# A change to a kernel

A Trainium2 kernel in Tile for eight cores. Each change is traced through the code before it is run; then its result is given, and at the end why.

## The inputs

From the reference program:

~~~python
kernel_name = 'mk_macaron_d1_jaxref_r2_d80416'
_drawn_inputs = setup_float32
def setup_float32(seed: int=0):
    np.random.seed(seed)
    _w = jnp.asarray
    def _L0_attn_setup():
        import jax, jax.numpy as jnp
        import numpy as np
        BSZ, T, D, N, R = (2, 1024, 1024, 16, 128)
        key = jax.random.key(0)
        ks = jax.random.split(key, 5)
        x = jax.random.normal(ks[0], (BSZ, T, D), dtype=jnp.float32)
        W_xproj = jax.random.normal(ks[1], (R + 2 * N, D), dtype=jnp.float32) * 0.02
        W_dt = jax.random.normal(ks[2], (D, R), dtype=jnp.float32) * 0.02
        b_dt = jnp.exp(jax.random.uniform(ks[3], (D,), minval=np.log(0.001), maxval=np.log(0.1)).astype(jnp.float32))
        A_log = jax.random.normal(ks[4], (D, N), dtype=jnp.float32) * 0.01
        D_param = jnp.ones((D,), dtype=jnp.float32)
        return {'x': x, 'W_xproj': W_xproj, 'W_dt': W_dt, 'b_dt': b_dt, 'A_log': A_log, 'D_param': D_param}
    _L0_attn_in = _L0_attn_setup()
    def _L0_ffn_setup():
        import jax, jax.numpy as jnp
        import numpy as np
        TOPK = 4
        key = jax.random.key(0)
        k_x, k_a, k_b, k_w, k_bias = jax.random.split(key, 5)
        b, s, h, j, a, r = (4, 1024, 1024, 1024, 64, 16)
        x = jax.random.normal(k_x, (b, s, h), dtype=jnp.float32)
        A = jax.random.normal(k_a, (a, r, h), dtype=jnp.float32) * 0.02
        B = jax.random.normal(k_b, (a, j, r), dtype=jnp.float32) * 0.02
        W = jax.random.normal(k_w, (j, h), dtype=jnp.float32) * 0.02
        bias = jax.random.normal(k_bias, (j,), dtype=jnp.float32) * 0.02
        return {'x': x, 'A': A, 'B': B, 'W': W, 'bias': bias}
    _L0_ffn_in = _L0_ffn_setup()
    _d = {'L0_attn_x': _L0_attn_in['x'], 'L0_attn_W_xproj': _L0_attn_in['W_xproj'], 'L0_attn_W_dt': _L0_attn_in['W_dt'], 'L0_attn_b_dt': _L0_attn_in['b_dt'], 'L0_attn_A_log': _L0_attn_in['A_log'], 'L0_attn_D_param': _L0_attn_in['D_param'], 'L0_ffn_A': _L0_ffn_in['A'], 'L0_ffn_B': _L0_ffn_in['B'], 'L0_ffn_W': _L0_ffn_in['W'], 'L0_ffn_bias': _L0_ffn_in['bias']}
    _x0 = _d['L0_attn_x']
    _d['L0_attn_x'] = jax.random.normal(jax.random.fold_in(jax.random.key(0), 1), (2, 2048, 1024), dtype=_x0.dtype)
    del _x0
    return _d
def setup_float32(seed=0):
    import zlib
    import numpy as np
    out = dict(_drawn_inputs(seed))
    spreads = {'L0_attn_D_param': (1.0, 0.2)}
    factors = {'L0_attn_b_dt': 5.578, 'L0_attn_A_log': 8.0, 'L0_ffn_A': 3.11, 'L0_ffn_bias': 3.66}
    for name, (base, spread) in spreads.items():
        noise = np.random.default_rng([zlib.crc32(name.encode()), seed]).standard_normal(out[name].shape)
        drawn = base * np.exp(spread * noise) if base else spread * noise
        out[name] = jnp.asarray(drawn.astype(out[name].dtype))
    for name, factor in factors.items():
        out[name] = (out[name] * factor).astype(out[name].dtype)
    return out
def setup_inputs():
    return {k: jnp.asarray(v).astype(jnp.bfloat16) for k, v in setup_float32(0).items()}
~~~

## The kernel

This version passes the check below. Parts that the changes do not touch are left out, as marked.

~~~python
# ... lines 1 to 4 stand in the diff
ALU = mybir.AluOpType
AX = mybir.AxisListType
P = 128
D = 1024
KB = D // P
T = 2048
NS = 16
NE = 64
NR = 16
NCORE = 8
CH = 512
# ... lines 16 to 21 stand in the diff
    whole = ("core_a", "core_b", "hbm")
    return {
        "L0_attn_W_dt": (quarter, None),
        "L0_attn_b_dt": (quarter,),
        "L0_attn_A_log": (quarter, None),
        "L0_attn_D_param": (quarter,),
        "L0_ffn_A": (whole, None, None),
        "L0_ffn_W": (whole, None),
# ... lines 30 to 72 stand in the diff
        self.steps = []
    def op(self, eng, cost, prio, fn, **_):
        self.steps.append(fn)
    def run(self):
        for token in ORDER.split():
            if token[-1] in "avg":
                yield self.steps[int(token[:-1])], ({"a": "ACT", "v": "DVE", "g": "POOL"}[token[-1]],)
            else:
                yield self.steps[int(token)], ()
def kernel(tc, ins, outs):
    nc = tc.nc
    out = outs[0]
    x = ins["L0_attn_x"]
    pid = nc.sync.partition_id()
    with (
        tc.tile_pool(name="const", bufs=1) as const,
        tc.tile_pool(name="dram", bufs=2, space=bass.MemoryType.DRAM) as dram,
        tc.tile_pool(name="pffn", bufs=2, space=bass.MemoryType.PSUM) as pffn,
        tc.tile_pool(name="pbu", bufs=2, space=bass.MemoryType.PSUM) as pbu,
        tc.tile_pool(name="py", bufs=2, space=bass.MemoryType.PSUM) as py,
        tc.tile_pool(name="xres", bufs=2) as xres,
        tc.tile_pool(name="ffn", bufs=2) as ffn,
        tc.tile_pool(name="x1p", bufs=4) as x1p,
        tc.tile_pool(name="exch", bufs=2) as exch,
        tc.tile_pool(name="scan", bufs=2) as scan,
    ):
        def load_x(c):
            xt = xres.tile([P, D], BF, name="xin")
            for b in range(2):
                nc.sync.dma_start(
                    out=xt[b * TI:(b + 1) * TI, :],
                    in_=x[b, bass.ds(c * CH + pid * TI, TI), :],
                )
            return xt
        AT = const.tile([P, NCORE, KB, P], BF, name="AT")
        WT = const.tile([P, NCORE, KB, P], BF, name="WT")
        BT = const.tile([P, NCORE, KB, P], BF, name="BT")
        WxT = const.tile([P, KB, 160], BF, name="WxT")
        WdtT = const.tile([P, 2, P], BF, name="WdtT")
        ident = const.tile([P, P], BF, name="ident")
        ident2 = const.tile([P, P], BF, name="ident2")
        bias0 = const.tile([P, D], BF, name="bias0")
        row0 = const.tile([P, P], BF, name="row0")
        Aneg = const.tile([P, 2, NS], F32, name="Aneg")
        bdt = const.tile([P, 2], F32, name="bdt")
        diagD = const.tile([P, 2, P], BF, name="diagD")
        mhalf = const.tile([P, 1], F32, name="mhalf")
        dAs = [const.tile([P, 4, CH], F32, name=f"dA{i}") for i in range(2)]
        def stage():
            t = scan.tile([P, NCORE, 4, TI], BF, name="Cbc", bufs=4)
            return t[:].rearrange("p R n i -> p (R n i)")
        AW, Braw, own01, own2x = stage(), stage(), stage(), stage()
        zeros = const.tile([P, 512], BF, name="zeros")
        nc.vector.memset(zeros[:], 0.0)
        Araw, Wraw = AW[:, 0:D], AW[:, D:2 * D]
        owns = [t.rearrange("p (k m) -> p k m", m=P) for t in (own01[:, 0:D], own01[:, D:2 * D], own2x[:, 0:D])]
        Wx0 = own2x[:, D:2 * D]
        nc.sync.dma_start(out=Araw, in_=ins["L0_ffn_A"].rearrange("a r h -> (a r) h"))
        nc.sync.dma_start(out=Wraw, in_=ins["L0_ffn_W"][:, :])
        xin = {0: load_x(0)}
        Bf = ins["L0_ffn_B"].rearrange("a j r -> a (j r)")
        nc.sync.dma_start(out=Braw[0:NE, :], in_=Bf)
        nc.sync.dma_start(out=Braw[NE:P, 0:P * NR - 1], in_=Bf[:, 1:])
        nc.vector.memset(bias0[:], 0.0)
        Wx1 = const.tile([32, D], BF, name="Wx1")
        Wd = const.tile([P, 2, P], BF, name="Wd")
        small = const.tile([P, 2, NS + 2], BF, name="small")
        nc.sync.dma_start(out=Wx0, in_=ins["L0_attn_W_xproj"][0:P, :])
        nc.sync.dma_start(out=Wx1[:], in_=ins["L0_attn_W_xproj"][P:160, :])
        nc.sync.dma_start(out=Wd[:], in_=ins["L0_attn_W_dt"].rearrange("(c p) r -> p c r", p=P))
        nc.sync.dma_start(out=small[:, :, 0:NS], in_=ins["L0_attn_A_log"].rearrange("(c p) n -> p c n", p=P))
        nc.sync.dma_start(out=small[:, :, NS], in_=ins["L0_attn_b_dt"].rearrange("(c p) -> p c", p=P))
        nc.sync.dma_start(out=small[:, :, NS + 1], in_=ins["L0_attn_D_param"].rearrange("(c p) -> p c", p=P))
        nc.sync.dma_start(out=bias0[0:1, :], in_=ins["L0_ffn_bias"][None, :])
        xin[1] = load_x(1)
        nc.gpsimd.memset(ident[:], 1.0)
        nc.gpsimd.affine_select(
            out=ident[:], in_=ident[:], pattern=[[1, P]], compare_op=ALU.is_equal,
            fill=0.0, base=0, channel_multiplier=-1,
        )
# ... lines 153 to 158 left out
        env = {}
        pl = Recorder()
        add = pl.op
        V, A, E, G, N = "DVE", "ACT", "PE", "POOL", "NET"
        def tile(key, pool, shape, dt, name, **kw):
            env[key] = pool.tile(shape, dt, name=name, **kw)
            return env[key]
# ... lines 166 to 169 left out
        def tp_tile(key, fast, shape, dt=BF):
            return tile(key, pbu if fast else pffn, shape, dt, "bu" if fast else "acc")
        def transposes(u, ktp, ksrc, get, prio, fast, w=()):
# ... lines 173 to 183 left out
        def layernorm(u, src, prio, fast, seq=(), tfast=None):
# ... lines 185 to 187 left out
            def small(key):
                tile(("mv", u), ffn, [P, 2], F32, "mvar", bufs=3)
                tile(("rstd", u), ffn, [P, 1], F32, "rstd", bufs=3)
                tile(("nm", u), ffn, [P, 1], F32, "nm", bufs=3)
# ... lines 192 to 203 left out
            else:
                def s1():
                    small(u)
                    tile(kx, ffn, [P, D], BF, "xn", bufs=1)
# ... lines 208 to 220 left out
            def norm():
                if fast:
                    tile(kx, ffn, [P, D], BF, "xn", bufs=1)
# ... lines 224 to 228 left out
        def copy_halves(key, dkey, mk, prio, fast, post=()):
# ... lines 230 to 241 left out
        def ffn_ops(u, src, dst, mkdst, dalloc, prio, dp, fast, after=()):
# ... lines 243 to 248 left out
            copy_halves(ktp, kxT, lambda: tile(kxT, ffn, [P, KB, P], BF, "xT", bufs=1), nx(), fast, [("xT", kxT)])
            ksq, kvs, kn2 = ("sq", u), ("vsb", u), ("n2", u)
            vsh = {}
            for s in range(2):
                kv = ("vec", u, s)
                hr = slice(s * 8, (s + 1) * 8)
                def vec(k0, s=s, kv=kv):
                    if k0 == 0:
                        tile(kv, pffn, [P, 512], F32, "acc")
                    for k in range(k0, k0 + 4):
                        rhs = AT[:, :, k, s * 64:(s + 1) * 64].rearrange("p R (r a) -> p r R a", r=8)
# ... lines 260 to 263 left out
                def sqf(s=s, kv=kv, hr=hr):
                    if s == 0:
                        tile(ksq, ffn, [P, NR, NE], F32, "sq", bufs=1)
                        tile(kvs, ffn, [P, NR, NE], BF, "vsb", bufs=1)
# ... lines 268 to 286 left out
            def vsum(rs):
                if rs.start == 0:
                    env["mvec", u] = ffn.tile([P, NR, NE], BF, name="mvec", bufs=1)
# ... lines 290 to 294 left out
            def rvf(e, rs):
                if rs.start == 0:
                    tile(krv, ffn, [P, NR, NE], BF, "rv", bufs=1)
# ... lines 298 to 345 left out
            copy_halves(ktp2, krT, lambda: tile(krT, ffn, [P, KB, P], BF, "rvT", bufs=1), step[0], fast, [("rvT", krT)])
# ... lines 347 to 368 left out
        def first(c, prio, dp, fast=False, after=()):
# ... lines 370 to 380 left out
            def pay(b, e):
                if b == 0:
                    tile(kpay, exch, [P, 4, 2, PAY], BF, "pay", bufs=1)
                for bb in range(2):
                    q = slice(2 * b, 2 * b + 2)
                    cp(e,
                        env[kpay][:, q, bb, 0:2 * TI].rearrange("p q (c i) -> p q c i", c=2),
                        env["half", ktp][b][:, :, bb * TI:(bb + 1) * TI].rearrange("p (q c) i -> p q c i", c=2))
# ... lines 389 to 391 left out
            def proj(j):
# ... lines 393 to 396 left out
                for k in range(KB):
                    q, cc = divmod(k, 2)
                    nc.tensor.matmul(env["z", c][j], WxT[:, k, off:off + P], env[kpay][:, q, :, cc * TI:(cc + 1) * TI],
# ... lines 400 to 403 left out
            def rest(j, e):
                zz = env["z", c][j].rearrange("p (b i) -> p b i", b=2)
                if j == 0:
                    cp(e, env[kpay][:, :, :, 2 * TI:], zz.unsqueeze(1).to_broadcast([P, 4, 2, TI]))
                else:
                    tile(kb, exch, [P, 4, 2, TI], BF, "bcs", bufs=1)
                    cp(e,
                        env[kb][96:128], zz[96:128].unsqueeze(1).to_broadcast([32, 4, 2, TI]))
            add(A if fast else (A, V), 0.48 if fast else (0.48, 0.6), p, lambda e=A: rest(0, e), r=[kpz, (kpz, 0)], w=[kpay])
            add(V if fast else (A, V), 0.6 if fast else (0.48, 0.6), p, lambda e=V: rest(1, e), r=[kpz, (kpz, 1)], w=[kb], alloc=[("bcs", kb)])
            def send():
                U = tile(kU, exch, [P, NCORE, PAY], BF, "U", bufs=3)
                bcd = tile(("bcd", c), dram, [NCORE, 32, TI], BF, "bcd", bufs=NCH)
                with tc.collective(replica_groups=GROUPS, shared_outs=[U[:], bcd[:]], sems=2, stream=f"x{c}") as cc:
                    n1 = cc.remote_dma_broadcast_einops(
                        bcd[:], env[kb][96:128].rearrange("p q b f -> p (q b) f"), remote_sem=cc.sems[1],
                        rearrange="R p S f -> S R p f")
                    n0 = cc.remote_dma_broadcast_einops(
                        U[:], env[kpay][:].rearrange("p q b f -> p (q b) f"), remote_sem=cc.sems[0],
                        rearrange="R p S f -> S p R f")
                    cc.wait_inc(cc.sems[0], n0, acquire=[U[:]])
                    cc.wait_inc(cc.sems[1], n1, acquire=[bcd[:]])
# ... lines 426 to 429 left out
        def prep(c, p, dp, fast=False):
            kU, kBT, kpz, kd, kdx = ("U", c), ("BTt", c), ("dpz", c), ("delta", c), ("dx", c)
            def ldB():
                BTt = tile(kBT, scan, [NS, NCORE, TI], BF, "BTt")
                nc.sync.dma_start(out=BTt[:], in_=env["bcd", c][:, 0:NS, :].rearrange("R n i -> n R i"))
            add(N, 0, p, ldB, r=[("bcd", c)], w=[kBT], lat=2.2)
            def dproj(ch):
                if ch == 0:
                    tile(kpz, pbu, [P, 2, CH], F32, "bu")
                nc.tensor.matmul(env[kpz][:, ch, :], WdtT[:, ch, :], env[kU][:, :, 2 * TI:], start=True, stop=True)
# ... lines 440 to 442 left out
            def sp(chs):
                if chs[0] == 0:
                    tile(kd, scan, [P, 2, CH], F32, "delta")
# ... lines 446 to 455 left out
            if c > 0:
                def dec():
                    d = tile(kdd, scan, [P, 2, NS], F32, "dec")
                    for ch in range(2):
                        nc.scalar.activation(d[:, ch, :], Aneg[:, ch, :], ACT.Exp, scale=env[kd][:, ch, 0:1])
                    tile(("inc", c), scan, [P, 2, NS], BF, "inc")
                add(A, 0.4, p, dec, tbl=1, r=[kd], w=[kdd])
            kb, kBt = ("tpb", c), ("Bt", c)
            def trB():
                t = tp_tile(kb, fast, [P, 4, NS])
                f = env[kBT][:].rearrange("n R i -> n (R i)")
# ... lines 467 to 469 left out
            def cpB(e=V):
                tile(kBt, scan, [P, 4, NS], F32, "Bt")
# ... lines 472 to 474 left out
            def mul(e, ch):
                if ch == 0:
                    tile(kdx, scan, [P, 2, CH], BF, "dx", bufs=1)
                (nc.vector if e == V else nc.gpsimd).tensor_tensor(
                    env[kdx][:, ch, :].rearrange("p (R i) -> p R i", R=NCORE),
                    env[kd][:, ch, :].rearrange("p (R i) -> p R i", R=NCORE),
                    env[kU][:, :, ch * TI:(ch + 1) * TI], ALU.mult)
# ... lines 482 to 487 left out
            def cpD(ch, e):
                if ch == 0:
                    tile(kdT, scan, [P, 2, 4, P], BF, "dxT")
# ... lines 491 to 500 left out
        def load_group(c, g, p):
            n0 = 4 * g
            kC, kD = ("Cbc", c, g), ("diagB", c, g)
            def ldC():
                Cbc = tile(kC, scan, [P, NCORE, 4, TI], BF, "Cbc", bufs=4)
                nc.sync.dma_start(
                    out=Cbc[:].rearrange("p R n i -> p R (n i)"),
                    in_=env["bcd", c][:, NS + n0:NS + n0 + 4, :].rearrange("R n i -> R (n i)").unsqueeze(0)
                    .to_broadcast([P, NCORE, 4 * TI]))
            add("CDMA", 1.6, p, ldC, r=[("bcd", c)], w=[kC], alloc=[("Cbc", kC)], lat=2.2)
            def dg(tb, e):
                if tb == 0:
                    tile(kD, scan, [P, 4, 4, P], BF, "diagB", bufs=3)
# ... lines 514 to 527 left out
        def main(c, p0, dp):
# ... lines 529 to 537 left out
            for g in range(4):
                for ch in range(2):
                    ky = ("yp", c, ch)
                    for pr in (2 * g, 2 * g + 1):
                        idx = 4 * g + 2 * ch + pr % 2
                        n0, p = 2 * pr, p0 + idx * dp
                        if ch == 0 and pr % 2 == 0:
# ... lines 545 to 550 left out
                            elif c + 1 < NCH:
                                load_group(c + 1, g - 2, p + 1)
                        kC, kD = ("Cbc", c, g), ("diagB", c, g)
# ... lines 554 to 560 left out
                        add(A, 1.23, p, exps, tbl=1, r=[kd, (kd, ch), "Aneg"], w=[kA])
                        def bu(ch=ch, n0=n0, kbu=kbu, kD=kD):
                            t = tile(kbu, pbu, [P, 2, CH], F32, "bu")
                            for j in range(2):
                                for tb in range(4):
                                    nc.tensor.matmul(t[:, j, tb * P:(tb + 1) * P], env[kdT][:, ch, tb, :],
                                                     env[kD][:, tb, (n0 + j) % 4, :], start=True, stop=(tb > 0 or c == 0))
                                    if tb == 0 and c > 0:
                                        nc.tensor.matmul(t[:, j, 0:1], ident[:], env["inc", c][:, ch, n0 + j:n0 + j + 1],
                                                         start=False, stop=True)
                        add(E, 0.45, p - 3 * dp, bu, r=[kdT, (kdT, ch), kD] + [(kD, tb) for tb in range(4)] + ([("inc", c, ch, g)] if c else []), w=[kbu, "buseq"], alloc=[("pbu", kbu)])
                        def sc(dA=dA, kbu=kbu, kh=kh, khc=khc):
                            tile(khc, scan, [P, 2, CH], BF, "hc", bufs=4)
                            h = tile(kh, scan, [P, 2, CH], BF, "h", bufs=4)
                            nc.vector.tensor_tensor_scan(
                                h[:].rearrange("p j t -> p (j t)"), dA.rearrange("p j t -> p (j t)"),
                                env[kbu][:].rearrange("p j t -> p (j t)"), 0.0, ALU.mult, ALU.add)
                        add(V, 2.2, p, sc, r=[kA, kbu], w=[kh, khc], alloc=[("h", kh), ("hc", khc)])
                        if c + 1 < NCH:
                            def keep(e, ch=ch, n0=n0, kh=kh):
                                if ch == 0 and n0 == 0:
                                    tile(kst, scan, [P, 2, NS], F32, "hstate")
                                cp(e, env[kst][:, ch, n0:n0 + 2], env[kh][:, :, CH - 1])
                            first_st = idx == 0
                            add((A, V), (0.1, 0.08), p + 2 * dp, keep, r=[kh] + ([] if first_st else [kst]), w=[(kst, ch, g)] + ([kst] if first_st else []),
                                alloc=[("st", kst)] if first_st else [])
                        def cm(e, j, n0=n0, kh=kh, khc=khc, kC=kC):
                            (nc.vector if e == V else nc.gpsimd).tensor_tensor(
                                env[khc][:, j, :].rearrange("p (R i) -> p R i", R=NCORE),
                                env[kh][:, j, :].rearrange("p (R i) -> p R i", R=NCORE),
                                env[kC][:, :, (n0 + j) % 4, :], ALU.mult)
                        for j in range(2):
                            last = c == NCH - 1 and idx == 15
                            add((V,) if last else (G, V), (0.34,) if last else (1.11, 0.34), p + 0.5, lambda e, j=j, cm=cm: cm(e, j), r=[kh, kC],
                                w=[(khc, j)])
                        def ysum(n0=n0, khc=khc, ky=ky, ch=ch):
                            if n0 == 0:
                                tile(ky, py, [P, CH], F32, "yp")
                                nc.tensor.matmul(env[ky][:], diagD[:, ch, :], env["U", c][:, :, ch * TI:(ch + 1) * TI],
                                                 start=True, stop=False)
                            for j in range(2):
                                nc.tensor.matmul(env[ky][:], ident[:], env[khc][:, j, :], start=False, stop=(n0 + j == NS - 1))
                        add(E, 0.45, p, ysum, r=[khc, (khc, 0), (khc, 1), ("U", c), "WdtT"], w=[ky] + (["last"] if c == NCH - 1 and idx == 15 else []), alloc=[("yp", ky)] if pr == 0 else [])
            for ch in range(2):
                ky = ("yp", c, ch)
                p = p0 + (14 + ch) * dp
                kyp = ("ypay", c, ch)
                def yev(e, ky=ky, kyp=kyp, ch=ch):
                    tile(kyp, exch, [P, NCORE, TI], BF, f"ypay{ch}", bufs=1)
                    cp(e, env[kyp][:], env[ky][:].rearrange("p (S i) -> p S i", S=NCORE))
                add((A, V), (0.48, 0.6), p, yev, r=[ky], w=[kyp, ("yslot", ch)])
                def ysend(kyp=kyp, ch=ch):
                    yr = tile(("yr", c, ch), exch, [P, NCORE, TI], BF, f"yr{ch}")
                    with tc.collective(replica_groups=GROUPS, shared_outs=[yr[:]], sems=1, stream=f"y{c}{ch}") as cc:
                        ni = cc.remote_dma_broadcast_einops(yr[:], env[kyp][:], remote_sem=cc.sems[0],
                                                            rearrange="R p S f -> S p R f")
                        cc.wait_inc(cc.sems[0], ni, acquire=[yr[:]])
                add(N, 0, p, ysend, r=[kyp, ("yslot", ch)], w=[("yr", c, ch)], lat=2.8)
        def second(c, p, dp, fast=False, after=()):
            kx2, kx3 = ("x2", c), ("x3", c)
            ka = [("yacc", c, s) for s in range(2)]
            for s in range(2):
                def ya(s=s):
                    acc = tile(ka[s], pffn, [P, 512], F32, "acc")
                    nc.tensor.matmul(acc[:], ident[:], env["x1", c][:, s * 512:(s + 1) * 512], start=True, stop=False)
                    for k in range(4):
                        kk = s * 4 + k
                        nc.tensor.matmul(acc[:, k * P:(k + 1) * P],
                                         env["yr", c, kk % 2][:].rearrange("p (q b) i -> p q (b i)", b=2)[:, kk // 2],
                                         ident[:], start=False, stop=(k == 3))
                add(E, 0.45, p, ya, r=[("x1", c), ("yr", c, 0), ("yr", c, 1), *after], w=[ka[s]], alloc=[("acc", ka[s])])
                def ev(e=V if fast and s else A, s=s):
                    if s == 0:
                        tile(kx2, ffn, [P, D], BF, "x2", bufs=1)
                    sl = slice(s * 512, (s + 1) * 512)
                    cp(e, env[kx2][:, sl], env[ka[s]][:])
                add(((V if s else A) if fast else (A, V)), ((0.6 if s else 0.5) if fast else (0.5, 0.6)), p, ev, r=[ka[s]], w=[kx2, (kx2, s)], alloc=[] if s else [("x2", kx2)])
            if fast:
                warm(6, [ka[1]], [], 2, p)
            p = ffn_ops(("s", c), kx2, kx3, lambda: tile(kx3, ffn, [P, D], BF, "x3", bufs=1), [("x3", kx3)], p + dp, dp, fast, after)
# ... lines 641 to 646 stand in the diff
                        n0 = cc.remote_dma_broadcast_einops(ev, env[kx3][:, sl], remote_sem=cc.sems[0],
                                                            repeat="R p f -> S p R f")
# ... lines 649 to 655 stand in the diff
        def weights():
            for i, (raw, key) in enumerate(((Araw, "AT"), (Wraw, "WT"), (Braw, "BT"))):
                kr, kt, ko = ("raw", i), ("wtp", i), ("own", i)
                add(N, 0, -900, lambda: None, w=[kr], lat=4.0 + 0.8 * i)
                dst = (AT, WT, BT)[i]
                if i < 2:
                    def tr(i=i, raw=raw, kt=kt):
                        t = tile(kt, pbu, [P, KB, P], BF, "bu")
                        for h in range(KB):
                            nc.tensor.transpose(t[:, h, :], raw[:, h * P:(h + 1) * P], ident[:])
                    add(E, 0.86, -900 + i, tr, r=[kr], w=[kt], alloc=[("pbu", kt)])
                    def ev(h, i=i, kt=kt):
                        fn = nc.vector.tensor_copy if h else nc.scalar.copy
                        hs = slice(4 * h, 4 * h + 4)
                        if i == 0:
                            fn(owns[0][:, hs].rearrange("p k (r a) -> p k r a", r=NR),
                               env[kt][:, hs].rearrange("p k (a r) -> p k r a", r=NR))
                        else:
                            fn(owns[1][:, hs], env[kt][:, hs])
                    for h in range(2):
                        add(V if h else A, 0.5, -900 + i, lambda h=h, ev=ev: ev(h), r=[kt], w=[(ko, h), (*ko, h)])
                else:
                    add(V, 1.13, -890, lambda: nc.vector.tensor_copy(
                        owns[2], Braw.rearrange("p (j k e) -> p k j e", k=KB, e=2)[:, :, :, 0]),
                        r=[kr, ("own", 1, 0), ("own", 1, 1)], w=[(ko, 0), (ko, 1)])
                def send(i=i, dst=dst):
                    with tc.collective(replica_groups=GROUPS, shared_outs=[dst[:]], sems=1, stream=f"w{i}") as cc:
                        n = cc.remote_dma_broadcast_einops(
                            dst[:].rearrange("p R k m -> p R (k m)"), owns[i].rearrange("p k m -> p (k m)"),
                            remote_sem=cc.sems[0], repeat="R p f -> S p R f")
                        cc.wait_inc(cc.sems[0], n, acquire=[dst[:]])
                add("WDMA", 5.83, -900 + i, send, r=[(ko, 0), (ko, 1)], w=[key], lat=2.0)
        def smalls(p):
            add(N, 0, p, lambda: None, w=["wx"], lat=7.5)
            for h0 in range(0, KB, 4):
                k = ("wxtp", h0)
                def tr(h0=h0, k=k):
                    t = tile(k, pbu, [P, 4, 160], BF, "bu")
                    for h in range(4):
                        nc.tensor.transpose(t[:, h, 0:P], Wx0[:, (h0 + h) * P:(h0 + h + 1) * P], ident[:])
                        nc.tensor.transpose(t[:, h, P:160], Wx1[:, (h0 + h) * P:(h0 + h + 1) * P], ident[0:32, 0:32])
                add(E, 1.3, p, tr, r=["wx"], w=[k], alloc=[("pbu", k)])
                add(A, 0.6, p, lambda h0=h0, k=k: nc.scalar.copy(WxT[:, h0:h0 + 4, :], env[k][:]), r=[k], w=["WxT"])
            def trd():
                t = tile("wdtp", pbu, [P, 2, P], BF, "bu")
                for c in range(2):
                    nc.tensor.transpose(t[:, c, :], Wd[:, c, :], ident[:])
            add(E, 0.2, p, trd, r=["wx"], w=["wdtp"], alloc=[("pbu", "wdtp")])
            def rest():
                nc.vector.tensor_copy(WdtT[:], env["wdtp"][:])
                nc.vector.tensor_copy(bdt[:], small[:, :, NS])
                for c in range(2):
                    nc.vector.tensor_scalar_mul(diagD[:, c, :], ident[:], small[:, c, NS + 1:NS + 2])
            add(V, 0.6, p, rest, r=["wdtp"], w=["WdtT"])
            def ae():
                env["aexp"] = const.tile([P, 2, NS], F32, name="aexp")
                nc.scalar.activation(env["aexp"][:], small[:, :, 0:NS], ACT.Exp)
            add(A, 0.15, p, ae, tbl=1, r=["wx"], w=["aexp"])
            add(V, 0.1, p, lambda: nc.vector.tensor_scalar_mul(Aneg[:], env["aexp"][:], -1.0), r=["aexp"], w=["Aneg"])
        def warm(n, r, w, tag, prio):
            kt = ("warm", tag)
            def go(i):
                if i == 0:
                    tile(kt, pffn, [P, 512], F32, "acc")
                for _ in range(2):
                    nc.tensor.matmul(env[kt][:], row0[:], zeros[:], start=True, stop=True)
            for i in range(n):
                add(E, 0.44, prio, lambda i=i: go(i), r=r, w=[kt] + (w if i == n - 1 else []),
                    alloc=[] if i else [("acc", kt)])
        for c in range(2):
            env["xin", c] = xin[c]
        weights()
        smalls(-150)
        add(N, 0, 0, lambda: None, w=["zero"], lat=1.5)
        warm(12, ["zero"], [], 0, -600)
        first(0, -800, 1, fast=True)
        def preload():
            nc.scalar.activation(env["aexp"][:, 0, 0:1], bdt[:, 0:1], ACT.Softplus)
        add(A, 0.1, -750, preload, tbl=2, r=["WdtT", "Aneg", ("pay", 0), (("pay", 0), 0)], w=["aexp"])
        prep(0, -700, 1, fast=True)
        def at(i):
            c, idx = divmod(i, 16)
            return [("h", c, idx // 2 % 2, idx // 4 * 2 + idx % 2)]
        first(1, 1, 0.3, after=[("pay", 0)])
        prep(1, 0, 0.1)
        main(0, 0, 1)
        first(2, 4, 1.5, after=at(4))
        prep(2, 22, 0.1)
        main(1, 16, 1)
        second(0, 18, 1.5, after=at(17))
        first(3, 34, 0.3, after=at(18))
        prep(3, 38, 0.1)
        main(2, 32, 1)
        second(1, 36, 0.3, after=at(39))
        main(3, 48, 1)
        second(2, 48, 1.5)
# ... lines 752 to 757 stand in the diff
~~~

## The check

Each version is built for the chip and then run in the instruction-level simulator with its race detector on. The run must end, and the outputs must be finite and agree with the reference within bounds. A version can fail by a data race, a semaphore race, a deadlock, NaN or inf, wrong values, a read of memory that it has not written, or a refusal by the build. The simulator fills memory that was never written with NaN and refuses most reads of bytes that still belong to an earlier tile. Tile gives a tile its slot at its first write; tiles of one tag take their slots in the order in which the code first writes them, while other ready work may be reordered; a deadlock over slots is found when the kernel is built.

## Change 1, to the kernel above

~~~diff
--- before.py
+++ after.py
@@ -1,4 +1,5 @@
 from concourse import bass, mybir
+from concourse.replica_groups import get_cc_xor_peer_info
 BF = mybir.dt.bfloat16
 F32 = mybir.dt.float32
 ACT = mybir.ActivationFunctionType
@@ -16,6 +17,7 @@
 NCH = T // CH
 TI = CH // NCORE
 PAY = 3 * TI
+ARRIVED = 2 * (4 * 16 + 4 * 8)
 GROUPS = [list(range(8))]
 def input_shard_spec():
     quarter = ("core_a", "core_b")
@@ -30,43 +32,43 @@
         "L0_ffn_B": (None, whole, None),
     }
 ORDER = """
-13 307 22 10 5 0 35 23 24 25 1 6 2 3 36 4 26 7 37 27 20 28 21 8 38 16 11 39 18 29 19 30 40 31 42 32 9 33 41 34 43 14
-44 15 17 45 48 46 12 47 49 52 50 51 59 53 54 60 55 61 56 57 58 63 62 65 64 101 67 66 68 69 73 70 71 72 74 75 76 77 78
-79 80 81 82 83 84 87 102 85 103 104 86 88 204 105 106 171 89 107a 90 93 91 108 94 172v 161 162g 92 95 165g 176 164v
-163g 96 166 98 112 174g 97 175g 173v 99 177 167a 100 113 178 168a 170g 184 169g 183 109 179v 180g 191 209 185 181g 110
-111a 114 120 116 188g 115a 117 190 118 187g 121 119 216 198 182 197 192 189 122g 205a 206g 199 210 223 194g 123 124a
-208g 195g 211 217 193a 230 125 202g 200a 196 207g 126 218 308 213g 224 127a 128 201g 242 214v 309 186v 225 221g 249
-129 220g 310 203 552 130 226v 228g 256 311 131 312 212a 219a 227g 313 215 132v 231 314 232 133 229 243 315a 222 134
-250 244 233a 235g 135 320 234g 263 316 245v 136 247g 251 317 275 137 257 318 246g 321 319a 138 282 258 254g 264 139
-322 253g 248 140a 236 141a 324 276 260g 323a 325 142 259a 289 143 326 261g 328 327 145a 144a 329 146 265 330g 262 255
-147 148 377 267v 283 266a 268g 296 277 331 237 269 332a 153 280v 149 278a 279g 150 154a 284 378a 270 333 151 238g 336
-380g 240g 241v 239g 252v 290 287g 334 285a 152 291 155g 297 337 335a 271g 389 370 373 371 293v 156 272g 369 338 372
-374 375 274g 158v 292a 157a 273g 298 396 339 294g 159 382 383 381g 295 340v 379g 160a 281 301v 300g 341 384 390 286g
-302 403 410 288 342 305a 391 386g 397 343 306 387g 385a 303a 415 344 404 398 304 393g 388 392a 411a 345 394g 414a 399v
-416 346 405 400g 347 429 513 413g 422 412g 395 348v 401g 514v 406a 436 423 299v 376 417 407g 402 349a 515 408g 350
-516a 351 517 424 420g 430 409 418a 353a 419g 352a 448 354 518 437 431 427g 421 455 426g 356 355 476 425a 438 449 519
-434g 428 432a 462 433g 520 357 450 441g 358 469 361 435 521 362a 439a 359 440g 522 456 444v 452g 443 523 457 442 453g
-447a 463 360 445g 454 524v 446g 470 464 460g 529 488 623g 525 481 626g 618 614 526 615 466g 619 451v 458v 616 471 625a
-530 467g 527 482 528a 363g 531 468 533 532a 489 534 366g 502 364 535 537 536 474g 365a 465a 624a 367 459g 538 483 495
-539g 461 368a 486v 496 627 473g 490 540 485g 655 541a 475 553 542 472v 620 497 492g 484a 634 543 493g 503 544a 554
-491v 617 500g 498v 477v 628 555 550 487 504 480g 494 478a 499g 545 641 556 629 506g 635 505a 509a 501 479a 557 510 546
-507g 648 621 558 642 636 631g 622 559 660 508 632g 547 560a 643 638g 649 667 561 639g 511a 633 630a 637a 650 512 562
-674 645g 640 646g 563 661 564a 569 668 644a 653g 681 565 662 656g 651a 566 658g 659a 657g 647 669 567 664g 675 568a
-548 663a 693 665g 573 570 672g 549a 571 700 551 572 666 652g 574 670v 676 654 575g 682 576 678v 707 671v 694 677v 683
-673 577a 578 695 714 686g 758 579 685g 684a 759v 701 726 697g 679v 760 702 680 698g 761a 687 762 581 580a 763 704g 764
-582 705g 733 765 583 766 696a 584 703v 767 768 585a 708 586 715 709 699 769a 706 770 587 711v 740 771 716 727 588 774
-772 719v 718g 775 589 773a 728 747 590 734 782 776 777a 591 730g 729a 778 710a 717a 592 779 731g 783 593a 780 594a 781
-741 595 596 784v 732 597a 598a 712v 785 599 742 713 786a 720 787 600 601 834 744v 743a 745g 735 788 688 602 603 746
-604 789v 606 748 805 607v 722v 795 790 689g 749 691g 723g 605 791 608g 750v 792 690v 725g 810 751v 724g 797 801 609
-804 803 798 793 692g 802 736v 800 610v 816 752g 737v 738v 811 799 611v 794a 739 806g 721 812 822 753 796 807g 817 808g
-612 756a 809g 754a 757 818 613a 813g 755 828 823 814g 839 824 829 819g 815 845 915 820g 917 916a 830 840 825g 851 821
-835g 918a 826g 919 841 846 831g 857 827 832g 837a 920 852 847 921 843g 833 863 842g 922 858 853 923 869 844 849g 836a
-924 864 848g 859 925 838a 855g 850 926a 854g 875 865 870 927 861g 881 928 860g 871 887 856 867g 876 929 931 866g 930a
-877 893 932 872g 882 933 939 873g 934a 935 899 936 879g 937 888 938 862 878g 940 880 889 941g 868 874 883 894 890g 942
-891g 943a 885v 900 905 884g 895 947 886 901 906 897g 948 896g 892 907 949 903g 898 902g 950 908v 909v 904 911v 910 912
-944 913a 914 945 946a 951a 954 952 955 958 956 959 957 968 960 962 961 963 969 964 965 970 966 971 967 953 972 973 974
-975 976 977 980 978 979 981 984 991 982 983 985 992 986 987 993 988 989 994 990 995 997 996 998 999 1000 1001 1002
-1005 1003 1004 1006
+5 10 0 35 22 307 13 23 24 25 1 6 2 3 36 4 26 7 37 27 20 28 21 8 38 29 11 16 39 18 30 19 31 32 40 9 33 42 34 41 43 14
+44 15 17 45 48 46 12 52 49 47 50 59 51 53 60 54 55 61 56 57 63 62 65 58 64 101 67 66 68 69 73 70 71 72 74 75 76 77 78
+79 80 81 82 83 84 87 102 85 103 104 88 86 204 105 106 171 89 107a 90 93 91 108 94 172v 161 162g 92 95 165g 176 164v
+173g 96 166 98 112 163g 97 174g 99 175g 177 167a 100 113 178 168a 170g 109 169g 183 184 180g 191 209 185 181g 110 179a
+111a 114 120 116 188g 115a 117 186a 190 118 187g 182 119 121 197 189 216 192 198 122g 205g 199 210 223 207g 123 195g
+124a 208g 194v 217 193a 230 211 201g 196 128 202g 218 129 206g 212a 308 214g 224 552 242 203 309 130 219v 225 220g 249
+125 221g 310 126 213v 228g 200v 256 311 131 312 226a 127a 227g 313 231 132a 243 232 314 133 229 215 222 134 315v 233a
+235g 135 250 244 316 234g 263 317 136 236 251 245a 247g 318 257 319a 320 275 137 246g 321 138 282 252v 258 254g 139
+322 248 253g 140a 264 141a 324 276 260g 259a 323a 142 325 289 143 326 261g 328 327 144a 145a 255 146 265 330g 329 262
+148 147 237 267v 283 296 268g 277 331 270 266a 269 332a 153 284 149 280g 154a 150 378a 377 336 151 238g 240g 333 239v
+287g 278v 285v 380v 290 241v 381g 152 297 291 155g 334 279g 389 337 298 271g 338 335a 274g 396 156 293g 339 157a 373
+158v 272g 382 281 300g 369 340v 159 383 372 160a 370 374 371 301v 390 273g 341 384 294g 403 379g 295 286g 292a 302 342
+299a 391 385a 343 397 387g 410 288 305a 303a 386g 306 376 404 394v 415 304 344 392v 375 398 393g 388 422 345 395 411a
+346 416 400g 405 513 429 347 401g 413a 414g 402 514v 399a 436 408g 423 348v 406v 515 417 349a 407g 516a 350 517 412g
+351 409 424 419g 448 430 420g 353a 352a 518 437 431 455 426g 354 421 427g 418a 519 425v 449 438 434g 356 355 443 432a
+462 428 433g 520 357 450 439a 440g 358 469 361 435 521 359 441g 362v 456 522 444v 453g 655 523 451v 457 442 481 452g
+463 446g 454 445g 524v 470 460g 464 360 525 458a 488 623g 526 626g 447a 363g 614 529 471 527 625a 467g 530 465a 528a
+482 366g 619 533 531 489 532a 615 472v 620 534 364 473g 624a 537 535 536 495 466g 538 474g 502 483 367 468 539g 365a
+475 368a 486v 496 459g 627 490 540 485g 476 541a 461 484a 553 542 618 616 491v 493g 497 634 543 492g 503 544a 554 617
+499g 477v 628 555 550 487 504 478g 494 479a 545 500g 509a 498a 480a 556 510 629 507g 546 648 557 635 506g 547 505a 641
+558 621 636 632g 622 559 630a 660 642 631g 501 560a 508 643 639g 649 511a 561 637a 667 512 638g 562 650 644a 645g 674
+661 633 656g 563 640 658g 564a 662 668 681 657g 565 646g 659a 566 652g 569 693 675 669 664g 647 567 548 651a 653g 568a
+663a 573 570 549a 672g 670a 700 571 551 572 654 665g 682 574 671g 676 666 575g 673 678v 694 677a 707 683 679g 576 577a
+680 686v 701 714 685g 684v 695 758 578 759a 760 702 687 696a 697g 761a 579 726 581 762 698v 705v 704v 733 703v 582 763
+580v 764 583 584 765 766 708 767 585a 715 709 768 586 699 706 769a 710v 727 587 716 711g 588 774 740 770 589 728 590
+771 747 734 772 775 719v 773a 730g 591 729a 717v 741 718v 776 778 731g 592 777a 779 782 593a 780 594a 781 595 596 732
+784v 597a 783 598a 712v 599 735 785 713 786a 720 787 600 601 721 736v 742 737g 788 738g 688 602 789a 603 745v 606 744g
+748 743a 604 607v 795 805 790 749 689g 691g 791 690g 806a 608g 752v 792 692v 605 751v 808g 834 609 611g 746 610v 753
+750a 810 800 801 802 799 722g 739 797 798 804 756v 811 725g 816 754v 757 817 723g 803 812 793 755 724g 822 807g 612
+794a 818 613a 813g 796 839 823 917 814g 828 915 824 829 819g 815 845 916a 830 840 825g 918a 919 826g 851 920 846 841
+831g 827 857 832g 921 847 852 842g 833 863 843g 809a 922 858 820v 848g 853 821 869 923 844 849g 835a 924 864 855g 875
+859 850 925 838g 836a 837g 926a 854g 865 870 881 927 860g 928 861g 871 887 856 867g 876 929 931 930a 866g 935 893 877
+932 872g 882 933 873g 862 934a 868 936 899 879g 939 937 938 878g 940 883 941g 880 874 888 889 894 905 884g 942 885g
+943a 895 900 890g 947 891g 886 901 897g 906 892 896g 944 907 903g 945 902g 898 948 909v 911a 908v 946v 912 904 910 952
+954 913a 949 914 950 955 951a 956 957 958 960 959 962 953 968 963 961 964 969 965 966 970 967 971 972 973 974 975 976
+977 980 978 984 981 979 991 982 983 985 992 986 987 993 988 989 994 990 995 997 996 998 999 1000 1001 1002 1005 1003
+1004 1006
 """
 class Recorder:
     def __init__(self):
@@ -641,6 +643,8 @@
             for s in range(2):
                 kev = ("ev", c, s)
                 def gather(s=s, kev=kev):
+                    if fast:
+                        return
                     sl = slice(s * 512, (s + 1) * 512)
                     ev = tile(kev, exch, [P, NCORE, 512], BF, "ev", bufs=2)[:]
                     with tc.collective(replica_groups=GROUPS, shared_outs=[ev], sems=1, stream=f"o{c}{s}") as cc:
@@ -649,7 +653,7 @@
                         cc.wait_inc(cc.sems[0], n0, acquire=[ev])
                     for b in range(2):
                         for h in range(2):
-                            (nc.scalar if fast and b else nc.sync).dma_start(
+                            nc.sync.dma_start(
                                 out=out[b, c * CH:(c + 1) * CH, sl].rearrange("(R i) d -> i R d", R=NCORE)[:, 4 * h:4 * h + 4],
                                 in_=ev[b * TI:(b + 1) * TI, 4 * h:4 * h + 4])
                 add("ODMA", 6.2, p, gather, r=[(kx3, s)], w=[kev], alloc=[("ev", kev)], lat=3.0)
@@ -752,6 +756,29 @@
         warm(4, ["last"], [], 1, 0)
         second(3, 64, 1, fast=True)
         eng = mybir.EngineType
-        with tc.manual_schedule(engines={eng.PE, eng.Activation, eng.DVE}):
+        with tc.manual_schedule(engines={eng.PE, eng.Activation, eng.DVE, eng.Pool}):
             for fn, on in pl.run():
                 fn(*on)
+        x3 = env["x3", NCH - 1]
+        last = [scan.tile([P, NCORE, 256], BF, name="Cbc", bufs=4) for _ in range(4)]
+        for t in last:
+            nc.gpsimd.memset(t[:], 0.0)
+        arrived = 0
+        with tc.collective(replica_groups=GROUPS, shared_outs=[t[:] for t in last], sems=2, stream="last") as cc:
+            for arm in tc.SwitchCoreId([eng.Pool], n=128):
+                rank = arm.logical % NCORE
+                root = get_cc_xor_peer_info(arm.logical, rank)
+                if arm.logical < NCORE:
+                    arrived += 2 * root.peer_dma_mask.bit_count()
+                for h in range(4):
+                    cc.remote_dma(last[h][:, rank], x3[:, h * 256:(h + 1) * 256], remote_sem=cc.sems[h // 2],
+                                  pid=root.peer_pid, routing_id=root.peer_routing_id, dma_engine_mask=root.peer_dma_mask)
+                if rank == 0:
+                    for s in range(2):
+                        cc.wait_inc(cc.sems[s], ARRIVED, acquire=[t[:] for t in last[2 * s:2 * s + 2]])
+        assert arrived == ARRIVED
+        for h in range(4):
+            for b in range(2):
+                (nc.scalar if b else nc.sync).dma_start(
+                    out=out[b, (NCH - 1) * CH:, h * 256:(h + 1) * 256].rearrange("(R i) d -> i R d", R=NCORE),
+                    in_=last[h][b * TI:(b + 1) * TI])
~~~

### Trace

1. The diff, in order.
   - An import of `get_cc_xor_peer_info`.
   - A constant `ARRIVED = 2 * (4 * 16 + 4 * 8)`, which is 192.
   - A new `ORDER` string: same recorder steps, other sequence and some other engine letters.
   - `gather` returns at once when `fast`, so chunk 3 no longer allocates `ev` or opens `o30` and `o31`.
   - The remaining output DMAs always use `nc.sync`.
   - `manual_schedule` also takes `eng.Pool`.
   - A new tail: four tiles of tag `Cbc`, four Pool memsets, a collective `last` with two semaphores, and eight output DMAs.

2. Does the early return leave a reader without data? `ev` is local to `gather`, and no printed line reads `env[kev]`. Only `second(3, 64, 1, fast=True)` sets `fast` in `second`, so chunks 0, 1 and 2 keep both broadcasts. `add` still records the step, so the indices in `ORDER` do not shift. The return is consistent with a replacement in the tail.

3. With `fast` false, the old `(nc.scalar if fast and b else nc.sync)` already chose `nc.sync`. That edit changes nothing for chunks 0 to 2.

4. Does the new `ORDER` call a consumer too early? It opens with `5 10 0 35 22 307 13`, the same set as `13 307 22 10 5 0 35`. It ends `1002 1005 1003 1004 1006`, as before. In the middle, `316 g?` does not occur: `316` stays bare, while `186v` became `186a` and `200a` became `200v`. The `cp` steps take ACT or DVE, and `cm` takes POOL or DVE. Spot checks such as `162g`, `163g`, `173g` match steps that carried `g` before. The left-out recorder lines prevent mapping every number, so no early consumer can be claimed.

5. Can ordering Pool too make a cycle? The recorder issues each step once, and every core runs the same string. A Pool operation that follows a send follows it on all eight cores. Through data alone, a cycle needs a consumer called before its producer, and step 4 found none.

6. Are the `Cbc` slots free and large enough? An old tile `[P, NCORE, 4, TI]` holds 8 * 4 * 64 * 2 = 4096 bytes per partition. A new one, `[P, NCORE, 256]`, holds 8 * 256 * 2 = 4096. The tag keeps `bufs=4`. The last four earlier tiles are chunk 3's groups 0 to 3, whose readers are the `cm` multiplications. The four memsets are first writes after those in code order, so each takes a slot once its group's `cm` calls are done. Space does not grow.

7. Is the memset legal and does it fill everything? Pool writes SBUF only, bf16, all 128 partitions and all 8 * 256 columns. Every byte that the output DMAs read has therefore been written on every core, so no NaN comes from fresh memory.

8. The routing, by hand. For `arm.logical` 0, `rank` is 0 and the peer is 0 xor 0 = 0. For logical 1 it is 1 xor 1 = 0; for 5, 5 xor 5 = 0; for 7, 7 xor 7 = 0. For logical 13, `rank` is 5 and 13 xor 5 = 8, the first core of its group. The name `root` agrees. Each core sends `x3[:, h * 256:(h + 1) * 256]` into `last[h][:, rank]` of the root. At h = 0 that is columns 0 to 255, at h = 3 columns 768 to 1023.

9. Do the semaphore totals agree? `cc.sems[h // 2]` gives semaphore 0 for h = 0, 1 and semaphore 1 for h = 2, 3, two DMAs per sender each. `arrived` adds `2 * bit_count` over logical 0 to 7, and `assert arrived == ARRIVED` closes the sum at 192 during the build. The Trainium skill's DMA page says that only the full count means that all data has landed. The root waits for the complete total on both semaphores, so two DMAs sharing one cannot release it early.

10. Can a sender's write meet the root's memset? The tiles are in `shared_outs` of `tc.collective`, and the memsets precede the collective, so its ready handshake covers them. The acquire lists, `last[0:2]` and `last[2:4]`, cover all four tiles for the root's output reads. Each sender reads its own `x3`, which no later line overwrites. No race appears there.

11. Is the output layout right on the root? `x3` partitions are b * 64 + i. `out[b, 1536:, h * 256:...]` viewed as `i R d` is 64 by 8 by 256, and `last[h][b * TI:(b + 1) * TI]` is 64 by 8 by 256 as well. R is the sending rank, and `load_x` used `c * CH + pid * TI`. The root writes the right rows.

12. What do ranks 1 to 7 write? `if rank == 0` guards only the waits; no DMA targets any core but the root. On rank 5, for example, all four tiles contain only the memset's 0.0. The eight output DMAs stand outside the switch, so rank 5 executes them too. Its `out[b, 1536:2048, :]` becomes zeros, including its own slice, since even `last[h][:, 5]` goes to the root. The replaced `gather` used `repeat="R p f -> S p R f"` and gave every core all slices.

13. Do zeros matter? `out = outs[0]` exists on each core, the printed sharding names inputs only, and previously each core wrote all of `out`. Nothing printed limits the comparison to rank 0. If each core's output counts, a quarter of it is wrong on seven cores, finite and far from the reference. If only the first core's copy is read, the root's data is complete.

14. Weighing: slots, counts, routing and layout hold. The zeros of step 12 are certain on every schedule, and only the comparison's scope, which is not printed, decides whether they show. The forecast is wrong values, with considerable doubt because the root alone has a correct result.

Verdict before the run: it gives wrong values (chance of passing: 46 in 100).

### Result

The version passed the check.

## Why change 1 passed

A near version read memory that it had not written, or went out of bounds:

~~~text
concourse.bass_interp.WorkerFailure: Worker process crashed during simulation: 2 (exit code 1), 3 (exit code 1), 4 (exit code 1), 5 (exit code 1), 6 (exit code 1), 7 (exit code 1), 8 (exit code 1)
Worker 2 raised RuntimeError: Attempt to read data for sbuf tensor ev_3256 (id: 397) accessed memory that's potentially conflicting with
- ev_3065 (line 165, id: 377)
(The other workers' errors are in this exception's `raised`, and on stderr.)
~~~

From that version to this one:

~~~diff
--- before.py
+++ after.py
@@ -18,4 +18,5 @@
 TI = CH // NCORE
 PAY = 3 * TI
+ARRIVED = 2 * (4 * 16 + 4 * 8)
 GROUPS = [list(range(8))]
 def input_shard_spec():
@@ -760,19 +761,24 @@
                 fn(*on)
         x3 = env["x3", NCH - 1]
-        last = [exch.tile([P, NCORE, 512], BF, name="ev", bufs=2) for _ in range(2)]
+        last = [scan.tile([P, NCORE, 256], BF, name="Cbc", bufs=4) for _ in range(4)]
+        for t in last:
+            nc.gpsimd.memset(t[:], 0.0)
+        arrived = 0
         with tc.collective(replica_groups=GROUPS, shared_outs=[t[:] for t in last], sems=2, stream="last") as cc:
             for arm in tc.SwitchCoreId([eng.Pool], n=128):
-                rank = arm.logical % 8
+                rank = arm.logical % NCORE
                 root = get_cc_xor_peer_info(arm.logical, rank)
-                for s in range(2):
-                    cc.remote_dma(last[s][:, rank], x3[:, s * 512:(s + 1) * 512], remote_sem=cc.sems[s],
+                if arm.logical < NCORE:
+                    arrived += 2 * root.peer_dma_mask.bit_count()
+                for h in range(4):
+                    cc.remote_dma(last[h][:, rank], x3[:, h * 256:(h + 1) * 256], remote_sem=cc.sems[h // 2],
                                   pid=root.peer_pid, routing_id=root.peer_routing_id, dma_engine_mask=root.peer_dma_mask)
                 if rank == 0:
                     for s in range(2):
-                        cc.wait_inc(cc.sems[s], NCORE * 16, acquire=[last[s][:]])
-        for s in range(2):
+                        cc.wait_inc(cc.sems[s], ARRIVED, acquire=[t[:] for t in last[2 * s:2 * s + 2]])
+        assert arrived == ARRIVED
+        for h in range(4):
             for b in range(2):
-                for h in range(2):
-                    (nc.scalar if b else nc.sync).dma_start(
-                        out=out[b, (NCH - 1) * CH:, s * 512:(s + 1) * 512].rearrange("(R i) d -> i R d", R=NCORE)[:, 4 * h:4 * h + 4],
-                        in_=last[s][b * TI:(b + 1) * TI, 4 * h:4 * h + 4])
+                (nc.scalar if b else nc.sync).dma_start(
+                    out=out[b, (NCH - 1) * CH:, h * 256:(h + 1) * 256].rearrange("(R i) d -> i R d", R=NCORE),
+                    in_=last[h][b * TI:(b + 1) * TI])
~~~

The place most likely to break is ranks 1 to 7. Every core runs the eight output DMAs, which read all of `last`, yet each `cc.remote_dma` targets only the root, and only `rank == 0` announces a wait. On the other cores nothing remote fills these tiles.

What keeps their reads legal is `for t in last: nc.gpsimd.memset(t[:], 0.0)`. It is each tile's first local write, so the tile takes its `Cbc` slot there and owns its bytes before the DMAs read them.

The near version had no memset and used tag `ev`. Workers 2 to 8 failed and worker 1 is not listed: worker 2's read of `ev_3256` met bytes that still belonged to `ev_3065`. That fits seven cores on which the new tile was never written locally. The diff also mends a count that the message does not report: the near version announced `NCORE * 16`, which is 128, where one DMA per sender on each semaphore brings 96 by the masks that `ARRIVED` sums, so worker 1's absence does not show that the root was sound. The rule, a refused read of an earlier tile's bytes, comes from the message and the stated check.

On the root, `wait_inc` holds later accesses of its `acquire=` buffers. Each semaphore's list names its own two tiles, and `assert arrived == ARRIVED` ties the count to 192.

The seven other cores write zeros into their `out` for chunk 3. The pass shows that the comparison accepted this; likely only the root's copy counts.

On a chip. No chip run of this version is shown, and a pass in the simulator leaves that open.

The trace in hindsight. Steps 13 and 14 went wrong. Step 12 found rightly that ranks 1 to 7 store zeros; step 13 then gave weight to "Nothing printed limits the comparison to rank 0", and step 14 made wrong values the forecast. The forecast leaned, unchecked, on each core's copy being compared. The printed code leaned the other way: a root-only gather, with waits under `if rank == 0`, and a memset on every core whose zeros only the other cores store. Step 6 had that line as the slot's first write and step 7 as a guard against NaN, both rightly, but neither asked what it means on cores where nothing else writes the tiles.

Step 4 misreports `ORDER` in one place: the old string has `173v`, so `173g` does not match a step that carried `g` before. Its `162g`, `163g`, `316`, `186a` and `200v` are right, though many other letters changed too, and its "same set" for the opening is right. Step 5's conclusion leaned on those spot checks.

Step 9 gave the sum only through the assertion: 64 + 32 bits, doubled, is 192, which agrees.

To carry over. When an all-core broadcast becomes a gather to one root, check on each other core who first writes the receive tile before any DMA there reads it, and whether the other cores' results are compared at all.
